# Relational graph attention with segmented edge softmax and node normalization

A Trainium2 kernel in raw Bass, and a series of changes to it. Each change is traced through the code, then its result is given.

PE projects node features into per-relation query and key/value tables while DVE sorts packed edge keys and derives gather indices. GpSimd then gathers edge rows into `ring_v`, in super-tiles of `SB` = 4 tiles of 128 edges. For each chunk of `PERC` = 8 super-tiles, `piece(s)` spreads a segmented softmax over the steps: DVE scans for maxima and sums, PE transposes through `bank[6]` and `bank[7]`, and ACT copies the results out and fills `alT`. `AHEAD` steps after scoring, ACT and DVE scale the ring rows by `alT`, and PE aggregates them with one-hot matmuls into windows that ACT places in `acc`. Semaphores counted per chunk, step or tile order the engines, and `Chain` makes an engine wait for its own results.

## The inputs

The reference program's inputs, by name, type and shape:

~~~text
x: float32 [6250, 256]
src: int32 [100000]
dst: int32 [100000]
edge_type_5: int32 [100000]
L0_gnn_Wq: float32 [5, 256, 256]
L0_gnn_bq: float32 [5, 256]
L0_gnn_Wk: float32 [5, 256, 256]
L0_gnn_bk: float32 [5, 256]
L0_gnn_Wv: float32 [5, 256, 256]
L0_gnn_bv: float32 [5, 256]
L0_gnn_bias: float32 [256]
~~~

## The kernel

This version passes the check below. Parts that the changes do not touch are left out, as marked.

~~~python
from contextlib import ExitStack
import concourse.bass as bass
from concourse import mybir
P = 128
def gnn_kernel(nc, x, src, dst, etype, Wq, bq, Wk, bk, Wv, bv, bias, out):
    f32, i32, u16, bf16 = mybir.dt.float32, mybir.dt.int32, mybir.dt.uint16, mybir.dt.bfloat16
    ALU, ACT, AX = mybir.AluOpType, mybir.ActivationFunctionType, mybir.AxisListType
    DVE, SPE, ACTE = mybir.EngineType.DVE, mybir.EngineType.SP, mybir.EngineType.Activation
    N, C = x.shape
    R = Wq.shape[0]
    H = 4
    D = C // H
    E = src.shape[0]
    KC = C // P
    NT = -(-N // P)
    LASTN = N - (NT - 1) * P
    SCALE = float(D) ** -0.5
    EPS = 1e-5
    BIG = 1.0e38
    UNITS = 3 * R
    QC = -(-R // 2)
    NOQ = NT * QC
    NO = NOQ + NT * R
    CH = 2 * C
    SRCS = 8192
    F = 1024
    FH = F // P
    T = 800
    FULL = E // T
    assert FULL * T == E and T + NT <= F and 96 < FULL <= P
    DUM = NT
    PAD = 1.9999998807907104
    HI = 8192
    DUMMY = R * SRCS
    G = 32
    NCK = -(-(E + P * NT) // (P * G))
    TT = NCK * G
    USED = -(-(E + P * NT) // P)
    SB = 4
    NSB = TT // SB
    PERC = G // SB
    AHEAD = 12
    LAG = AHEAD + 1
    ACT_TILES = SB - 1
    KL = 5
    KS = 22
    KSTEP = next(k for k in range(1, KS) if k * KL % KS == 1)
    QS = 3
    W = P + 3
    ACCW = P * NT
    N0MAX = P * NT
    assert TT - SB < USED <= TT
    RB = 32
    ROWS = -(-USED // FH)
    BLK = -(-(N * R + ROWS + ROWS * (RB - 1)) // (RB * P))
    NQ = BLK * RB
    EASE = 72
    assert F % RB == 0 and FH * P == F
    kv_tab = nc.dram_tensor("kv_tab", (R * N, 2 * C), f32).ap()
    q_tab = nc.dram_tensor("q_tab", (N * R, C), f32).ap()
    q_seg = nc.dram_tensor("q_seg", (NQ * P, C), f32).ap()
    seg_tab = nc.dram_tensor("seg_tab", (P * F // RB, RB), i32).ap()
    rel_tab = nc.dram_tensor("rel_tab", (P, F), bf16).ap()
    base_tab = nc.dram_tensor("base_tab", (P, FH), i32).ap()
    kv_rows = kv_tab.rearrange("(r n) c -> n r c", n=N)
    q_rows = q_tab.rearrange("(n r) c -> n r c", r=R)
    q_seg_rows = q_seg.rearrange("(b q i) c -> b i q c", q=P, i=RB)
    rel_rows = rel_tab.rearrange("p f -> (p f)")
    NET = []
    TURNS = []
    cur = 1
    def add_layer(kind, dist):
        nonlocal cur
        NET.append((kind, dist, 0, cur))
        NET.append((kind, dist, 1, cur))
        cur = 1 - cur
# ... lines 77 to 96 left out
    OS = None
    for o in range(NO):
# ... lines 99 to 108 left out
        elif OS is None and pe_at >= sort_at + 100:
            OS = o
    OA = QC * (OS // QC + 1)
    OP = OS - 3
    assert OP not in turn_at and OP > max(turn_at)
    Z = NOQ - 3
    assert OS < OA < NOQ and Z + 15 + NCK + 4 < NO, Z
    ctx = ExitStack()
    with ctx:
        def sb(name, shape, dt=f32):
            return ctx.enter_context(nc.sbuf_tensor(name, shape, dt))
        def sem(name):
            return ctx.enter_context(nc.semaphore(name))
# ... lines 122 to 131 left out
        XF = sb("XF", [P, NCK, P + 1], bf16)
        PEN = sb("PEN", [P, P + 1], bf16)
# ... lines 134 to 139 left out
        REGION = 34394
        region = sb("region", [P, REGION])
        top = 0
        def cut(words):
            nonlocal top
            top += words
            assert top <= REGION, top
            return region[:, top - words:top]
# ... lines 148 to 150 left out
        XS = 4
        x_sb = cut(XS * C).rearrange("p (s c) -> p s c", s=XS)
        stage_q = cut(2 * R * C).rearrange("p (s w) -> p s w", s=2)
        PQ = 13
# ... lines 155 to 178 left out
        XT = bits_i.rearrange("p k n -> p (k n)").bitcast(f32)[:, 0:TT + 1]
# ... lines 180 to 191 left out
        RING = SB * KS * C
# ... lines 193 to 197 left out
        CS = 2 * PERC
# ... lines 199 to 209 left out
        XQ = 8
# ... lines 211 to 231 left out
        sums = ctx.enter_context(nc.psum_tensor("sums", [P, 4, 512], f32))
        bank = [sums[:, i, :] for i in range(4)]
        pairs = ctx.enter_context(nc.psum_tensor("pairs", [P, 2, 512], f32))
        bank += [pairs[:, i, :] for i in range(2)]
        bank += [ctx.enter_context(nc.psum_tensor(f"bank{i}", [P, 512], f32)) for i in (6, 7)]
# ... lines 237 to 279 left out
            def __init__(self, eng, sem):
                self.eng, self.sem, self.n = eng, sem, 0
            def go(self, ins):
                self.n += 1
                ins.then_inc(self.sem, 1)
            def join(self):
                self.eng.wait_ge(self.sem, self.n)
            def __call__(self, ins):
                self.go(ins)
                self.join()
        def chunk(o):
            if o < NOQ:
                c0 = (o % QC) * CH
                return o // QC, 2 * R * C + c0, min(CH, R * C - c0)
            return (o - NOQ) // R, (o - NOQ) % R * CH, CH
        def wait_evicted(eng, o):
            if o < OA:
                eng.wait_ge(s_evA, o + 1)
            else:
                eng.wait_ge(s_evD, o - OA + 1)
        def gathered(s):
            return 16 * SB * (s // KL + 1) - (16 * (TT - USED) if s == NSB - 1 else 0)
        def spot(s):
            return KSTEP * s % KS
        def piece(s):
            c, k = (s + 1) // PERC - 1, (s + 1) % PERC
            return (c, k) if 0 <= c < NCK else (0, PERC)
        def done_chunks(j):
            done = (j - EASE) * (NO - NOQ) // NQ
            return NOQ - OA + done if done > 0 else 0
        def wait_pq_out(eng):
            for i in range(PQ):
                eng.wait_ge(s_pqout[i], 16 * len(range(i, NQ, PQ)))
        def nodes(t):
            return P if t < NT - 1 else LASTN
        def group(g):
            assert NT % 4 == 1
            k = min(4, NT - 4 * g)
            return (P if 4 * g + k < NT else LASTN), 4 * (g % 2), k
        def parts(t):
            return ((0, P),) if t < NT - 1 else ((0, LASTN // 16 * 16), (LASTN // 16 * 16, LASTN))
        block = ctx.enter_context(nc.Block())
        @block.gpsimd
        def _(pool):
            c = Chain(pool, s_pool)
            def diagonal(t, base, step):
                c(nc.gpsimd.memset(t[:], 0.0))
                c(nc.gpsimd.affine_select(out=t[:], in_=t[:], compare_op=ALU.not_equal, fill=1.0,
                                          base=base, pattern=[[step, P]], channel_multiplier=1))
# ... lines 329 to 351 left out
            pool.dma_start(rel_tab[:, :], rel_b[:]).then_inc(s_tabs, 16)
            pool.wait_ge(s_blocks, 1)
            pool.dma_start(base_tab[:, :], base_i[:]).then_inc(s_tabs, 16)
            pool.dma_start(seg_tab.rearrange("(p b) i -> p (b i)", p=P), place[:]).then_inc(s_tabs, 16)
# ... lines 356 to 358 left out
            for b in range(BLK):
                pool.indirect_dma_start(seg_list[:, b * RB:(b + 1) * RB], None, seg_tab,
                                        bass.IndirectOffsetOnAxis(ap=blk_i[:, b:b + 1], axis=0)).then_inc(s_list, 16)
            pool.wait_ge(s_list, 16 * BLK)
            pool.wait_ge(s_qout[0], 16 * (NT // 2 + 2))
# ... lines 364 to 373 left out
            for s in range(NSB):
                if s >= KS - KL:
                    pool.wait_ge(s_agg, SB * (s - KS + KL + 1))
                if s >= KL:
                    pool.wait_ge(s_mul, 2 * (s - KL + 1))
# ... lines 379 to 393 left out
        def _(sp):
            def load_x(t):
                n = nodes(t)
                sp.dma_start(x_sb[0:n, t % XS, :], x[t * P:t * P + n, :]).then_inc(s_x[t % XS], 16)
# ... lines 398 to 414 left out
            def keep_queries(j):
                sp.wait_ge(s_pq[j % PQ], 16 * (j // PQ + 1))
                sp.dma_start(q_seg_rows[j // RB, j % RB], pq[:, j % PQ, :]).then_inc(s_pqout[j % PQ], 16)
            for t in range(NT):
                if t + XS < NT:
# ... lines 420 to 443 left out
            def load_xf(t):
                for lo, hi in parts(t):
                    sp.dma_start(xf[lo:hi, t % XQ, :], x[t * P + lo:t * P + hi, :]).then_inc(s_xf[t % XQ], 16)
# ... lines 447 to 460 left out
        def _(pe):
            pe.wait_ge(s_const, 1)
            def turn_x(t):
                n = nodes(t)
                pe.wait_ge(s_x[t % XS], 16 * (t // XS + 1))
                if t > 0:
                    pe.wait_ge(s_xTc, t)
                for k in range(KC):
                    done = nc.tensor.transpose(bank[4][:, k * P:k * P + n], x_sb[0:n, t % XS, k * P:(k + 1) * P],
                                               ident[0:n, 0:n])
                done.then_inc(s_xT, 1)
# ... lines 472 to 482 left out
            def prefix():
                pe.wait_ge(s_nblk, 1)
                nc.tensor.matmul(bank[7][:, 0:1], tri[:], nblk[:], start=True, stop=True)
                nc.tensor.matmul(bank[7][:, P:2 * P], nblk[:].broadcast_to([P, P]), tri[:], start=True, stop=True
                                 ).then_inc(s_prefix, 1)
            def cast_rows():
                pe.wait_ge(s_node, 1)
                nc.tensor.matmul(bank[5][:, 0:512], sel0[:], nodef[:, 0:512], start=True, stop=True)
                nc.tensor.matmul(bank[6][:, 0:TT - 512], sel0[:], nodef[:, 512:TT], start=True, stop=True)
                for u, (who, whose, first) in enumerate(((sel0, segp[:, 1:], 0), (selL, segp[:, 1:], G - 1),
                                                         (sel0, nodef, 0), (selL, nodef, G - 1))):
                    done = nc.tensor.matmul(bank[7][:, u * NCK:(u + 1) * NCK], who[:], whose[:, first:TT:G],
                                            start=True, stop=True)
                done.then_inc(s_cast, 1)
            def shift_rows():
                pe.wait_ge(s_castc, 1)
                for b, lo, hi in ((5, 0, 512), (6, 512, TT)):
                    nc.tensor.matmul(bank[b][:, 0:hi - lo], shiftm[:], segp[:, lo + 1:hi + 1], start=True, stop=False)
                    done = nc.tensor.matmul(bank[b][:, 0:hi - lo], wrapm[:], segp[:, lo:hi], start=False, stop=True)
                done.then_inc(s_shift, 1)
            def turn_same(k):
                pe.wait_ge(s_rep, k + 1)
                if k >= 2:
                    pe.wait_ge(s_X, k - 1)
                b = bank[5 + k % 2]
                nc.tensor.transpose(b[:, 0:P], by_head[:, k % 2, :], ident[:])
                nc.tensor.transpose(b[:, P:P + 1], by_head_next[:, k % 2, :], ident[0:1, 0:1]).then_inc(s_XR, 1)
            pe.wait_ge(s_const, 2)
            turn_x(0)
            pe.wait_ge(s_b3, 48)
            for o in range(NO):
# ... lines 514 to 523 left out
                if o < OA:
                    nc.tensor.matmul(bank[o % 4][0:n, 0:w], ones3[0:3, 0:n],
                                     b3[0:3, c0 - 2 * R * C:c0 - 2 * R * C + w], start=True, stop=False)
                for k in range(KC):
                    done = nc.tensor.matmul(bank[o % 4][0:n, 0:w], acc[:, k, t * P:t * P + n],
                                            w_sb[:, k, :, :].rearrange("p u c -> p (u c)")[:, c0:c0 + w],
                                            start=(k == 0 and o >= OA), stop=(k == KC - 1))
# ... lines 531 to 541 left out
                if Z + 13 <= o < Z + 13 + NCK:
                    turn_same(o - Z - 13)
            def turn_rows(c, m):
                pe.wait_ge(s_ends, 2 * c + m + 1)
                for u, col in enumerate((ends[:, 0, P - 1:P], ends[:, 1, 0:1],
                                         anyc[:, c, 2 - 2 * m:3 - 2 * m], anyc[:, c, 3 - 2 * m:4 - 2 * m])):
                    done = nc.tensor.transpose(bank[7][0:1, u * P:(u + 1) * P], col, ident[:])
                done.then_inc(s_rowT, 1)
            def turn_carries(c, m):
                pe.wait_ge(s_cr, 2 * c + m + 1)
                nc.tensor.transpose(bank[7][:, 0:1], cfw[:, 0:P], ident[0:1, 0:1])
                nc.tensor.transpose(bank[7][:, 1:2], cbw[:, 1:P + 1], ident[0:1, 0:1]).then_inc(s_carT, 1)
            def weights_a(s):
                c, k = piece(s)
                if k == 1:
                    turn_rows(c, 0)
                if k == 3:
                    turn_carries(c, 1)
                if k == 4:
                    pe.wait_ge(s_al, c + 1)
                    nc.tensor.transpose(bank[6][:, P:2 * P], al[:], ident[:]).then_inc(s_aT, 1)
            def weights_b(s):
                c, k = piece(s)
                if k == 0:
                    pe.wait_ge(s_sc, s + 1)
                    nc.tensor.transpose(bank[6][:, 0:P], sc[:, c % 2, :, :].rearrange("p h g -> p (h g)"), ident[:]
                                        ).then_inc(s_ST, 1)
                if k == 1:
                    turn_carries(c, 0)
                if k == 2:
                    turn_rows(c, 1)
            def aggregate(q):
                pe.wait_ge(s_oh, q + 1)
                if q > 0:
                    pe.wait_ge(s_cols, q)
                for i in range(SB):
                    if i < ACT_TILES:
                        pe.wait_ge(s_pay, ACT_TILES * q + i + 1)
                    else:
                        pe.wait_ge(s_pay_dve, q + 1)
                    for h in range(2):
                        done = nc.tensor.matmul(bank[i][:, h * W:(h + 1) * W], ring_v[:, i, spot(q), h * P:(h + 1) * P],
                                                oneh[:, q % 2, i, :], start=True, stop=True)
                    done.then_inc(s_agg, 1)
            def lift(s):
                pe.wait_ge(s_gotq[s % QS], 16 * SB * (s // QS + 1))
                pe.wait_ge(s_oht, s + 1)
                for half in range(2):
                    if s > 0:
                        pe.wait_ge(s_mul, 2 * (s - 1) + half + 1)
                    for i in (2 * half, 2 * half + 1):
                        done = nc.tensor.matmul(qk[:, i, :], oht[:, s % 2, i * P:(i + 1) * P], qring[:, s % QS, i, :],
                                                start=True, stop=True)
                    done.then_inc(s_lift, 1)
# ... lines 596 to 639 left out
        def _(act):
# ... lines 641 to 646 left out
            def copy_xT(t):
                n = nodes(t)
                act.wait_ge(s_xT, t + 1)
                nc.scalar.copy(acc[:, :, t * P:t * P + n],
                               bank[4][:, 0:C].rearrange("p (k n) -> p k n", k=KC)[:, :, 0:n]).then_inc(s_xTc, 1)
            def evict(o):
# ... lines 653 to 659 left out
                to = stage_q[0:n, t % 2, c0 - 2 * R * C:c0 - 2 * R * C + w] if o < NOQ else stage[0:n, t % 2, c0:c0 + w]
                nc.scalar.copy(to, bank[o % 4][0:n, 0:w]).then_inc(s_evA, 1)
            def store_kv(t):
                last = NOQ + R * (t + 1) - 1
                if last - R + 1 < OA:
                    wait_evicted(act, min(last, OA - 1))
                if last >= OA:
                    wait_evicted(act, last)
                for lo, hi in parts(t):
                    act.dma_start(kv_rows[t * P + lo:t * P + hi, :, :],
                                  stage[lo:hi, t % 2, :].rearrange("p (r c) -> p r c", r=R)).then_inc(s_kvout[t % 2], 16)
            def repeat_heads(k):
                act.wait_ge(s_XT, 1)
                if k >= 2:
                    act.wait_ge(s_XR, k - 1)
                nc.scalar.copy(by_head_next[:, k % 2, :].rearrange("p (h g) -> p h g", h=H),
                               XT[0:1, k * G + 1:(k + 1) * G + 1].unsqueeze(1).broadcast_to([1, H, G]))
                nc.scalar.copy(by_head[:, k % 2, :].rearrange("p (h g) -> p h g", h=H),
                               XT[:, k * G:(k + 1) * G].unsqueeze(1).broadcast_to([P, H, G])).then_inc(s_rep, 1)
            copy_xT(0)
            for o in range(NO):
# ... lines 681 to 684 left out
                if o in turn_at and TURNS[turn_at[o]][1] == "toR":
                    m = turn_at[o]
                    act.wait_ge(s_turn, 2 * m + 1)
                    nc.scalar.copy(keys[1 - TURNS[m][2]][:, 512:1024], bank[6][:]).then_inc(s_back, 1)
                if Z + 13 <= o < Z + 13 + NCK:
                    k = o - Z - 13
                    act.wait_ge(s_XR, k + 1)
                    nc.scalar.copy(XF[:, k, :], bank[5 + k % 2][:, 0:P + 1]).then_inc(s_X, 1)
                if Z + 12 <= o < Z + 12 + NCK:
                    repeat_heads(o - Z - 12)
                if o > NOQ and (o - NOQ) % R == 0:
                    store_kv((o - NOQ) // R - 1)
            for r in range(R):
                wait_evicted(act, NO - R + r)
                for lo, hi in parts(NT - 1):
                    act.dma_start(kv_rows[(NT - 1) * P + lo:(NT - 1) * P + hi, r, :],
                                  stage[lo:hi, (NT - 1) % 2, r * CH:(r + 1) * CH]).then_inc(s_kvout[(NT - 1) % 2], 16)
            def move_rows(n):
                act.wait_ge(s_rowT, n)
                nc.scalar.copy(rows[:], bank[7][0:1, :].rearrange("p (d n) -> p d n", d=4)).then_inc(s_row, 1)
            def move_carries(n):
                act.wait_ge(s_carT, n)
                nc.scalar.copy(car[:], bank[7][:, 0:2]).then_inc(s_car, 1)
            def weights_a(s):
                c, k = piece(s)
                if k == 1:
                    move_rows(2 * c + 1)
                if k == 2:
                    act.wait_ge(s_d, c + 1)
                    nc.scalar.activation(x_ex[:], d_sb[:], ACT.Exp, scale=SCALE).then_inc(s_exp, 1)
                    nc.scalar.copy(recM[:, :, c], M_sb[:, 0:P:P - 1])
                if k == 3:
                    move_carries(2 * c + 2)
            def take_weights(s):
                c, k = piece(s)
                if k == 4:
                    act.wait_ge(s_D, c + 1)
                    nc.scalar.copy(recD[:, :, c], D_sb[:, 0:P:P - 1])
                    act.wait_ge(s_aT, c + 1)
                    if c > 0:
                        act.wait_ge(s_pay, ACT_TILES * PERC * c)
                        act.wait_ge(s_pay_dve, PERC * c)
                    nc.scalar.copy(alT[:], bank[6][:, P:2 * P].rearrange("p (h g) -> p h g", h=H)).then_inc(s_alT, 1)
            def weights_b(s):
                c, k = piece(s)
                if k == 0:
                    act.wait_ge(s_ST, c + 1)
                    nc.scalar.copy(S_sb[:], bank[6][:, 0:P]).then_inc(s_S, 1)
                if k == 1:
                    move_carries(2 * c + 1)
                if k == 2:
                    move_rows(2 * c + 2)
            def payload(q, i, pair):
                if i == 0 and pair == 0:
                    act.wait_ge(s_alT, q // PERC + 1)
                    act.wait_ge(s_got[q % KL], gathered(q))
                g = SB * (q % PERC) + i
                for h in (2 * pair, 2 * pair + 1):
                    done = nc.scalar.activation(ring_v[:, i, spot(q), h * D:(h + 1) * D],
                                                ring_v[:, i, spot(q), h * D:(h + 1) * D], ACT.Copy,
                                                scale=alT[:, h, g:g + 1])
                if pair == 1:
                    done.then_inc(s_pay, 1)
            def load_nodes(q):
                n = min(2, NSB - q)
                _, at = nc.values_load_multi_w_load_instructions(
                    n0i[0:1, q * SB:(q + n) * SB], engines=[ACTE], min_val=0, max_val=N0MAX,
                    skip_runtime_bounds_check_because="the program limits them")
                return at
            def place_window(q, i, at):
                t = q * SB + i
                act.wait_ge(s_agg, t + 1)
                if t > 0:
                    act.wait_ge(s_placed, t)
                nc.scalar.copy(acc[:, :, bass.ds(at[(q % 2) * SB + i] + 1, P)],
                               bank[i][:, 0:2 * W].rearrange("p (h n) -> p h n", h=2)[:, :, 0:P]).then_inc(s_placed, 1)
            def take_columns(q):
                if q % PERC == 0 and q >= CS:
                    act.wait_ge(s_acc, SB * (q - PERC))
                    act.wait_ge(s_recc, q // PERC - 1)
                nc.scalar.copy(cols[:, q % CS], sums[:, :, 0:2 * W].rearrange("p i (h n) -> p i h n", h=2)[:, :, :, P:W]
                               ).then_inc(s_cols, 1)
            act.wait_ge(s_ready, 1)
            at = None
            for s in range(NSB + LAG + 1):
                u, q = s - AHEAD, s - LAG
                pays, places = 0 <= u < NSB, q > 0
                for i in range(SB):
                    if places:
                        place_window(q - 1, i, at)
                    if pays and i < 3:
                        payload(u, i // 2, i % 2)
                    if i == 0 and s > 0:
                        weights_b(s - 1)
                if places:
                    take_columns(q - 1)
                weights_a(s)
                if pays:
                    for i, pair in ((1, 1), (2, 0), (2, 1)):
                        payload(u, i, pair)
                take_weights(s)
                if 0 <= q < NSB and q % 2 == 0:
                    at = load_nodes(q)
            act.wait_ge(s_r4, 1)
            nc.scalar.activation(w4[0:64, :], d4[0:64, :], ACT.Exp, scale=SCALE).then_inc(s_r5, 1)
            def normalize(t):
                n = nodes(t)
                act.wait_ge(s_norm, t // 4 + 1)
                if t >= 8:
                    act.wait_ge(s_of[t % 8], 16 * (t // 8))
                nc.scalar.activation(of[0:n, t % 8, :], ys[0:n, t % 8, :], ACT.Identity,
                                     bias=shift[0:n, t % 8:t % 8 + 1], scale=rstd[0:n, t % 8:t % 8 + 1]
                                     ).then_inc(s_o, 1)
# ... lines 798 to 805 left out
        def _(dve):
# ... lines 807 to 817 left out
            dve.wait_ge(s_const, 1)
            c.go(nc.vector.tensor_scalar(first[:, T:T + DUM, 1], dum_i[:], float(HI), None, ALU.add))
            c(nc.vector.tensor_scalar(part_i[:, 1:2], part_i[:, 0:1], 1, None, ALU.bitwise_and))
            c.go(nc.vector.tensor_scalar(odd[:], part_i[:, 1:2], -2.0, 1.0, ALU.mult, ALU.add))
# ... lines 822 to 829 left out
            def sort_entry(e):
                kind, v, half, b = NET[e]
                if half == 0 and kind in ("flip", "half"):
                    dve.wait_ge(s_sort, e)
                if kind in ("flip", "half"):
                    a = keys[b].rearrange("p (q z m) -> p q z m", z=2, m=v)
                    to = keys[1 - b].rearrange("p (q z m) -> p q z m", z=2, m=v)
                    one, other_half = a[:, :, half, :], a[:, :, 1 - half, :]
                    if kind == "flip":
                        other_half = a[:, :, 1 - half, ::-1]
                    back = [m for m in range(len(TURNS)) if TURNS[m][0] == e - half and TURNS[m][1] == "toR"]
                    if back:
                        dve.wait_ge(s_turn, 2 * back[0] + 2)
                        dve.wait_ge(s_back, len([m for m in TURNS[0:back[0] + 1] if m[1] == "toR"]))
                        one, other_half = bank[5][:].unsqueeze(1), a[:, :, 1, :]
                    nc.vector.tensor_tensor(to[:, :, half, :], one, other_half,
                                            ALU.max if half else ALU.min).then_inc(s_sort, 1)
                else:
                    m = [u for u in range(len(TURNS)) if TURNS[u][0] == e - half and TURNS[u][1] != "toR"][0]
                    dve.wait_ge(s_turn, 2 * m + half + 1)
                    ps = bank[5 + half][:].rearrange("p (f n) -> p f n", n=P)
                    if kind == "sign":
                        nc.vector.tensor_tensor(keys[1 - b].rearrange("p (f n) -> p f n", n=P)[:, 4 * half:4 * half + 4, :],
                                                ps, signs[:, v, :].unsqueeze(1).broadcast_to([P, 4, P]), ALU.mult
                                                ).then_inc(s_sort, 1)
                    else:
                        nc.vector.tensor_copy(cT.rearrange("e (p f) -> e f p", f=FH)[:, 4 * half:4 * half + 4, :], ps
                                              ).then_inc(s_sort, 1)
            def indices(step):
                two = cT.bitcast(u16).rearrange("p (f z) -> p f z", z=2)
                if step == 0:
                    dve.wait_ge(s_sort, len(NET))
                    c.go(nc.vector.tensor_scalar(real[:], two[:, 0:TT, 0], float(DUMMY), None, ALU.is_lt))
                    c(nc.vector.tensor_scalar(segi[:], cT.bitcast(i32)[:, 0:TT], 13, 0xFFFF,
                                              ALU.logical_shift_right, ALU.bitwise_and))
                if step == 1:
                    c.go(nc.vector.memset(segp[:, 0:1], -1.0))
                    c.go(nc.vector.tensor_copy(lof[:], two[:, 0:TT, 0]))
                    c.go(nc.vector.tensor_copy(segp[:, 1:TT + 1], segi[:]))
                    c(nc.vector.tensor_scalar(segi[:], segi[:], 7, None, ALU.bitwise_and))
                if step == 2:
                    c(nc.vector.tensor_copy(nrel[:], segi[:]))
                    c.go(nc.vector.tensor_scalar(nodef[:], two[:, 0:TT, 1], -float(HI), None, ALU.add))
                    c(nc.vector.scalar_tensor_tensor(out=lof[:], in0=nrel[:], scalar=-float(SRCS - N), in1=lof[:],
                                                     op0=ALU.mult, op1=ALU.add))
                if step == 3:
                    c(nc.vector.tensor_tensor(kvidx[:], lof[:], real[:], ALU.mult))
                if step == 4:
                    nc.vector.tensor_scalar(nodef[:], nodef[:], float(P * NT), None, ALU.min).then_inc(s_node, 1)
                    dve.wait_ge(s_node, 1)
                    c(nc.vector.tensor_scalar(n0i[:], nodef[0:1, :], float(N0MAX), None, ALU.min))
                rel = lof
                if step == 7:
                    dve.wait_ge(s_cast, 1)
                    c.go(nc.vector.scalar_tensor_tensor(out=rel[:, 0:512], in0=bank[5][:], scalar=float(N0MAX),
                                                        in1=nodef[:, 0:512], op0=ALU.min, op1=ALU.subtract))
                    c.go(nc.vector.scalar_tensor_tensor(out=rel[:, 512:TT], in0=bank[6][:, 0:TT - 512],
                                                        scalar=float(N0MAX), in1=nodef[:, 512:TT], op0=ALU.min,
                                                        op1=ALU.subtract))
                    both = bank[7][:, 0:4 * NCK].rearrange("p (u c) -> p u c", u=4)
                    c.go(nc.vector.tensor_scalar(reci.rearrange("p (s c) -> p s c", s=2), both[0:1, 2:4, :],
                                                 float(ACCW - 2), None, ALU.min))
                    c(nc.vector.tensor_copy(same[:], both[:, 3, 0:NCK - 1]))
                    c.go(nc.vector.tensor_tensor(same[:], same[:], both[:, 2, 1:NCK], ALU.is_equal))
# ... lines 894 to 897 left out
                if step == 8:
                    head = recS[:, 0, 0:NCK].unsqueeze(2).broadcast_to([P, NCK, G])
                    c(nc.vector.tensor_tensor(is_head.rearrange("p (c g) -> p c g", g=G), seg3, head, ALU.is_equal))
                    c(nc.vector.tensor_tensor(is_head[:], is_head[:], real[:], ALU.mult))
                if step == 9:
                    tail = recS[:, 1, 0:NCK].unsqueeze(2).broadcast_to([P, NCK, G])
                    c(nc.vector.tensor_tensor(is_tail.rearrange("p (c g) -> p c g", g=G), seg3, tail, ALU.is_equal))
                    c(nc.vector.tensor_tensor(is_tail[:], is_tail[:], real[:], ALU.mult))
                if step == 10:
                    c(nc.vector.tensor_tensor(is_tail[:], is_tail[:], is_head[:], ALU.is_gt))
# ... lines 908 to 934 left out
            def ranks():
# ... lines 936 to 944 left out
                c.go(nc.vector.tensor_tensor(place[:], place[:], cum[:], ALU.subtract))
                c.go(nc.vector.tensor_scalar(base_l[:], cum[:, 0:F:P], 1.0, 0.0, ALU.subtract, ALU.max))
                c(nc.vector.tensor_scalar(cmp32[:], iota_f[:, 0:RB], float(RB), cum[:, F - 1:F], ALU.mult, ALU.is_lt))
                nc.vector.tensor_reduce(nblk[:], cmp32[:], AX.X, ALU.add).then_inc(s_nblk, 1)
                nc.vector.scalar_tensor_tensor(out=rel_b.rearrange("p (f n) -> p f n", n=P),
                                               in0=cum.rearrange("p (f n) -> p f n", n=P), scalar=1.0,
                                               in1=base_l.unsqueeze(2).broadcast_to([P, FH, P]), op0=ALU.subtract,
                                               op1=ALU.subtract).then_inc(s_ranks, 1)
                c(nc.vector.scalar_tensor_tensor(out=word[:], in0=seg_r[:], scalar=10, in1=place[:],
                                                 op0=ALU.logical_shift_left, op1=ALU.bitwise_or))
                c(nc.vector.tensor_scalar(seg_r[:], first_r[:], -1.0, None, ALU.mult))
                c(nc.vector.tensor_tensor(word[:], word[:], seg_r[:], ALU.bitwise_and))
                for k in range(10):
# ... lines 958 to 961 left out
                    c(nc.vector.tensor_tensor(word[:, 0:F - far], word[:, 0:F - far], moved[:, far:F], ALU.bitwise_or))
                c.go(nc.vector.tensor_scalar(place[:], word[:], 10, None, ALU.logical_shift_right))
                c(nc.vector.tensor_scalar(moved[:], word[:], 13, None, ALU.logical_shift_right))
                c(nc.vector.scalar_tensor_tensor(out=place[:], in0=moved[:], scalar=float(R - 8), in1=place[:],
                                                 op0=ALU.mult, op1=ALU.add))
                dve.wait_ge(s_prefix, 1)
                before, row = bank[7][:, 0:1], bank[7][:, P:2 * P].unsqueeze(1).broadcast_to([P, BLK, P])
                c.go(nc.vector.tensor_scalar(b32[:], before, float(RB), None, ALU.mult))
                c(nc.vector.tensor_scalar(bval[:], iota_f[:, 0:BLK], float(P), part_f[:, 0:1], ALU.mult, ALU.add))
                c.go(nc.vector.tensor_scalar(base_i[:], base_l[:], b32[:, 0:1], None, ALU.add))
                c(nc.vector.tensor_tensor(below[:], row, bval.unsqueeze(2).broadcast_to([P, BLK, P]), ALU.is_le))
                c(nc.vector.tensor_reduce(bcnt[:], below[:], AX.X, ALU.add))
                c(nc.vector.tensor_tensor(below[:], below[:], row, ALU.mult))
                c(nc.vector.tensor_reduce(bmax[:], below[:], AX.X, ALU.max))
                c(nc.vector.tensor_tensor(bval[:], bval[:], bmax[:], ALU.subtract))
                c(nc.vector.scalar_tensor_tensor(out=bval[:], in0=bcnt[:], scalar=float(F // RB), in1=bval[:],
                                                 op0=ALU.mult, op1=ALU.add))
                nc.vector.tensor_scalar(blk_i[:], bval[:], float(F // RB), float(P * F // RB - 1), ALU.subtract, ALU.min
                                        ).then_inc(s_blocks, 1)
            for e in range(len(NET)):
                sort_entry(e)
            dve.wait_ge(s_sort, len(NET))
            ranks()
            for step in range(4):
                indices(step)
            dve.wait_ge(s_b, 16 * 2 * R)
            dve.wait_ge(s_bq, 16 * R)
            for o in range(OS, NO):
                t, c0, w = chunk(o)
                n = nodes(t)
                if OA <= o < NOQ:
# ... lines 993 to 996 left out
                    nc.vector.tensor_tensor(stage_q[0:n, t % 2, q0:q0 + w], bank[o % 4][0:n, 0:w],
                                            bq_sb[0:n, q0:q0 + w], ALU.add).then_inc(s_evD, 1)
                if o >= NOQ:
                    if t >= 2 and c0 == 0:
                        dve.wait_ge(s_kvout[t % 2], 16 * (t // 2))
                    dve.wait_ge(s_proj, o + 1)
                    nc.vector.tensor_tensor(stage[0:n, t % 2, c0:c0 + w], bank[o % 4][0:n, 0:w],
                                            b_sb[0:n, c0:c0 + w], ALU.add).then_inc(s_evD, 1)
                if o >= Z + 4:
                    indices(o - Z)
# ... lines 1007 to 1014 left out
            c(nc.vector.memset(edge_rows[:], 0.0))
            nc.vector.memset(car[:], 0.0).then_inc(s_ready, 1)
            def turned_one_hot(s):
                dve.wait_ge(s_rel[s % QS], 16 * (s // QS + 1))
                if s >= 2:
                    dve.wait_ge(s_lift, 2 * (s - 1))
                nc.vector.tensor_scalar(oht[:, s % 2, :], bcr[:, s % QS, :], part_f[:, 0:1], None, ALU.is_equal
                                        ).then_inc(s_oht, 1)
# ... lines 1023 to 1031 left out
            def scores(s):
                dve.wait_ge(s_mul, 2 * s + 2)
                g = SB * (s % PERC)
                nc.vector.tensor_reduce(sc[:, (s // PERC) % 2, :, g:g + SB].rearrange("p h g -> p g h"),
                                        prod.rearrange("p i (h d) -> p i h d", h=H), AX.X, ALU.add).then_inc(s_sc, 1)
            def scans(to, data, flags, op, start):
                c.go(nc.vector.tensor_tensor_scan(to[:, 0, :], flags[:, 0:P], data[:], start[0], op[0], op[1]))
                return nc.vector.tensor_tensor_scan(to[:, 1, ::-1], flags[:, P:0:-1], data[:, ::-1], start[1],
                                                    op[0], op[1])
            def carries(k, m, op):
                dve.wait_ge(s_row, 2 * k + m + 1)
                c.go(nc.vector.tensor_tensor_scan(cfw[:, 1:P + 1], rows[:, 2, :], rows[:, 0, :], 0.0, op[0], op[1]))
                nc.vector.tensor_tensor_scan(cbw[:, P - 1::-1], rows[:, 3, ::-1], rows[:, 1, ::-1], 0.0, op[0], op[1]
                                             ).then_inc(s_cr, 1)
            peak, total = (ALU.add, ALU.max), (ALU.mult, ALU.add)
            def weights_a(s):
                k, age = piece(s)
                if age == 1:
                    c(nc.vector.tensor_scalar(PEN[:], XF[:, k, :], 1.0, BIG, ALU.subtract, ALU.mult))
                    dve.wait_ge(s_S, k + 1)
                    scans(ends, S_sb, PEN, peak, (-BIG, -BIG)).then_inc(s_ends, 1)
                if age == 2:
                    dve.wait_ge(s_car, 2 * k + 1)
                    c(scans(full, S_sb, PEN, peak, (car[:, 0:1], car[:, 1:2])))
                    c(nc.vector.tensor_tensor(M_sb[:], full[:, 0, :], full[:, 1, :], ALU.max))
                    nc.vector.tensor_tensor(d_sb[:], S_sb[:], M_sb[:], ALU.subtract).then_inc(s_d, 1)
                if age == 3:
                    carries(k, 1, total)
            def weights_b(s):
                k, age = piece(s)
                if age == 1:
                    carries(k, 0, peak)
                if age == 2:
                    dve.wait_ge(s_exp, k + 1)
                    scans(ends, x_ex, XF[:, k, :], total, (0.0, 0.0)).then_inc(s_ends, 1)
                if age == 3:
                    dve.wait_ge(s_car, 2 * k + 2)
                    c(scans(full, x_ex, XF[:, k, :], total, (car[:, 0:1], car[:, 1:2])))
                    c(nc.vector.tensor_tensor(D_sb[:], full[:, 0, :], full[:, 1, :], ALU.add))
                    nc.vector.tensor_tensor(D_sb[:], D_sb[:], x_ex[:], ALU.subtract).then_inc(s_D, 1)
                    dve.wait_ge(s_D, k + 1)
                    c(nc.vector.reciprocal(al[:], D_sb[:]))
                    nc.vector.tensor_tensor(al[:], al[:], x_ex[:], ALU.mult).then_inc(s_al, 1)
            def one_hot(q):
                if q >= 2:
                    dve.wait_ge(s_agg, SB * (q - 1))
                for i in range(SB):
                    t = q * SB + i
                    done = nc.vector.tensor_scalar(oneh[:, q % 2, i, :], iota_f[:, 1:W + 1], nrel[:, t:t + 1], None, ALU.is_equal)
                done.then_inc(s_oh, 1)
            def payload(q):
                dve.wait_ge(s_alT, q // PERC + 1)
                i = SB - 1
                g = SB * (q % PERC) + i
                v = ring_v[:, i, spot(q), :].rearrange("p (h d) -> p h d", h=H)
                nc.vector.tensor_tensor(v, v, alT[:, :, g:g + 1].broadcast_to([P, H, D]), ALU.mult).then_inc(s_pay_dve, 1)
            def sum_records(k):
                nc.vector.tensor_reduce(recT[:, :, :, k], cols[:, k % 2 * PERC:(k % 2 + 1) * PERC].rearrange(
                    "p s i h r -> p h r (s i)")[:, :, 0:2, :], AX.X, ALU.add).then_inc(s_recc, 1)
            def load_nodes(q):
                n = min(2, NSB - q)
                _, at = nc.values_load_multi_w_load_instructions(
                    n0i[0:1, q * SB:(q + n) * SB], engines=[DVE], min_val=0, max_val=N0MAX,
                    skip_runtime_bounds_check_because="the program limits them")
                return at
            def add_first(q, i, at):
                t, col = q * SB + i, at[(q % 2) * SB + i]
                if t > 0:
                    dve.wait_ge(s_acc, t)
                nc.vector.tensor_tensor(acc[:, :, bass.ds(col, 1)], acc[:, :, bass.ds(col, 1)],
                                        cols[:, q % CS, i, :, 2:3], ALU.add).then_inc(s_acc, 1)
            c(nc.vector.memset(acc[:, :, 0:1], 0.0))
            turned_one_hot(0)
            turned_one_hot(1)
            at = None
            for s in range(NSB + LAG + 2):
                u, q = s - AHEAD, s - LAG
# ... lines 1109 to 1152 left out
            c(nc.vector.tensor_reduce(mg4[0:64, :], mk[0:64], AX.X, ALU.max))
            nc.vector.tensor_tensor(d4[0:64, :], M4[0:64, :], mg4[0:64, :], ALU.subtract).then_inc(s_r4, 1)
            dve.wait_ge(s_r5, 1)
            nc.vector.tensor_tensor(dw4[0:64, :], w4[0:64, :], D4[0:64, :], ALU.mult).then_inc(s_r6, 1)
# ... lines 1157 to 1171 left out
            def add_record(j, at, width, values):
                if j > 0:
                    dve.wait_ge(s_racc, j)
                nc.vector.tensor_tensor(acc[:, :, bass.ds(at, width)], acc[:, :, bass.ds(at, width)], values, ALU.add
                                        ).then_inc(s_racc, 1)
# ... lines 1177 to 1202 left out
            def scale(g):
                n, lo, k = group(g)
                dve.wait_ge(s_var, 4 * g + k)
                dve.wait_ge(s_std, g + 1)
                c(nc.vector.reciprocal(rstd[0:n, lo:lo + k], std[0:n, lo:lo + k]))
                nc.vector.scalar_tensor_tensor(out=shift[0:n, lo:lo + k], in0=mv[0:n, lo:lo + k, 0], scalar=-1.0,
                                               in1=rstd[0:n, lo:lo + k], op0=ALU.mult, op1=ALU.mult).then_inc(s_norm, 1)
# ... lines 1210 to 1214 left out
_INS = ["x", "src", "dst", "edge_type_5", "L0_gnn_Wq", "L0_gnn_bq", "L0_gnn_Wk", "L0_gnn_bk", "L0_gnn_Wv",
        "L0_gnn_bv", "L0_gnn_bias"]
def kernel(**inputs):
# ... lines 1218 to 1222 left out
    args = [nc.dram_tensor(n, a.shape, mybir.dt.from_np(a.dtype), kind="ExternalInput").ap()
            for n, a in arrays.items()]
    out = nc.dram_tensor("out_0", inputs["x"].shape, mybir.dt.float32, kind="ExternalOutput").ap()
# ... lines 1226 to 1228 left out
~~~

## The check

Each version is built for the chip and then run in the instruction-level simulator with its race detector on. The run must end, and the outputs must be finite and agree with the reference within bounds. A version can fail by a data race (a PSUM bank conflict among them), a semaphore race, a deadlock, NaN or inf, wrong values, a read of memory that it has not written, or a refusal by the build. The simulator fills memory that was never written with NaN and refuses most reads of bytes that still belong to an earlier tile.

## Change 1, to the kernel above

This one passes the check and is taken as given; some later changes start from it.

~~~diff
--- before.py
+++ after.py
@@ -39,11 +39,11 @@
     SB = 4
     NSB = TT // SB
     PERC = G // SB
-    AHEAD = 12
+    AHEAD = 13
     LAG = AHEAD + 1
     ACT_TILES = SB - 1
     KL = 5
-    KS = 22
+    KS = 23
     KSTEP = next(k for k in range(1, KS) if k * KL % KS == 1)
     QS = 3
     W = P + 3
@@ -556,10 +556,7 @@
                 if k == 1:
                     turn_rows(c, 0)
                 if k == 3:
-                    turn_carries(c, 1)
-                if k == 4:
-                    pe.wait_ge(s_al, c + 1)
-                    nc.tensor.transpose(bank[6][:, P:2 * P], al[:], ident[:]).then_inc(s_aT, 1)
+                    turn_rows(c, 1)
             def weights_b(s):
                 c, k = piece(s)
                 if k == 0:
@@ -568,8 +565,11 @@
                                         ).then_inc(s_ST, 1)
                 if k == 1:
                     turn_carries(c, 0)
-                if k == 2:
-                    turn_rows(c, 1)
+                if k == 3:
+                    turn_carries(c, 1)
+                if k == 5:
+                    pe.wait_ge(s_al, c + 1)
+                    nc.tensor.transpose(bank[6][:, P:2 * P], al[:], ident[:]).then_inc(s_aT, 1)
             def aggregate(q):
                 pe.wait_ge(s_oh, q + 1)
                 if q > 0:
@@ -714,17 +714,10 @@
                     nc.scalar.activation(x_ex[:], d_sb[:], ACT.Exp, scale=SCALE).then_inc(s_exp, 1)
                     nc.scalar.copy(recM[:, :, c], M_sb[:, 0:P:P - 1])
                 if k == 3:
-                    move_carries(2 * c + 2)
-            def take_weights(s):
-                c, k = piece(s)
+                    move_rows(2 * c + 2)
                 if k == 4:
                     act.wait_ge(s_D, c + 1)
                     nc.scalar.copy(recD[:, :, c], D_sb[:, 0:P:P - 1])
-                    act.wait_ge(s_aT, c + 1)
-                    if c > 0:
-                        act.wait_ge(s_pay, ACT_TILES * PERC * c)
-                        act.wait_ge(s_pay_dve, PERC * c)
-                    nc.scalar.copy(alT[:], bank[6][:, P:2 * P].rearrange("p (h g) -> p h g", h=H)).then_inc(s_alT, 1)
             def weights_b(s):
                 c, k = piece(s)
                 if k == 0:
@@ -732,8 +725,16 @@
                     nc.scalar.copy(S_sb[:], bank[6][:, 0:P]).then_inc(s_S, 1)
                 if k == 1:
                     move_carries(2 * c + 1)
-                if k == 2:
-                    move_rows(2 * c + 2)
+                if k == 3:
+                    move_carries(2 * c + 2)
+            def take_weights(s):
+                c, k = piece(s)
+                if k == 6:
+                    act.wait_ge(s_aT, c + 1)
+                    if c > 0:
+                        act.wait_ge(s_pay, ACT_TILES * PERC * c)
+                        act.wait_ge(s_pay_dve, PERC * c)
+                    nc.scalar.copy(alT[:], bank[6][:, P:2 * P].rearrange("p (h g) -> p h g", h=H)).then_inc(s_alT, 1)
             def payload(q, i, pair):
                 if i == 0 and pair == 0:
                     act.wait_ge(s_alT, q // PERC + 1)
@@ -772,6 +773,8 @@
                 for i in range(SB):
                     if places:
                         place_window(q - 1, i, at)
+                    if i == 0:
+                        take_weights(s)
                     if pays and i < 3:
                         payload(u, i // 2, i % 2)
                     if i == 0 and s > 0:
@@ -782,7 +785,6 @@
                 if pays:
                     for i, pair in ((1, 1), (2, 0), (2, 1)):
                         payload(u, i, pair)
-                take_weights(s)
                 if 0 <= q < NSB and q % 2 == 0:
                     at = load_nodes(q)
             act.wait_ge(s_r4, 1)
@@ -873,7 +875,9 @@
                     c(nc.vector.scalar_tensor_tensor(out=lof[:], in0=nrel[:], scalar=-float(SRCS - N), in1=lof[:],
                                                      op0=ALU.mult, op1=ALU.add))
                 if step == 3:
-                    c(nc.vector.tensor_tensor(kvidx[:], lof[:], real[:], ALU.mult))
+                    c(nc.vector.tensor_tensor(lof[:], lof[:], nodef[:], ALU.subtract))
+                    c(nc.vector.tensor_tensor(lof[:], lof[:], real[:], ALU.mult))
+                    c(nc.vector.tensor_tensor(kvidx[:], lof[:], nodef[:], ALU.add))
                 if step == 4:
                     nc.vector.tensor_scalar(nodef[:], nodef[:], float(P * NT), None, ALU.min).then_inc(s_node, 1)
                     dve.wait_ge(s_node, 1)
~~~

## Change 2, on top of change 1

~~~diff
--- before.py
+++ after.py
@@ -785,6 +785,7 @@
                 if pays:
                     for i, pair in ((1, 1), (2, 0), (2, 1)):
                         payload(u, i, pair)
+                take_weights(s)
                 if 0 <= q < NSB and q % 2 == 0:
                     at = load_nodes(q)
             act.wait_ge(s_r4, 1)
@@ -875,9 +876,7 @@
                     c(nc.vector.scalar_tensor_tensor(out=lof[:], in0=nrel[:], scalar=-float(SRCS - N), in1=lof[:],
                                                      op0=ALU.mult, op1=ALU.add))
                 if step == 3:
-                    c(nc.vector.tensor_tensor(lof[:], lof[:], nodef[:], ALU.subtract))
-                    c(nc.vector.tensor_tensor(lof[:], lof[:], real[:], ALU.mult))
-                    c(nc.vector.tensor_tensor(kvidx[:], lof[:], nodef[:], ALU.add))
+                    c(nc.vector.tensor_tensor(kvidx[:], lof[:], real[:], ALU.mult))
                 if step == 4:
                     nc.vector.tensor_scalar(nodef[:], nodef[:], float(P * NT), None, ALU.min).then_inc(s_node, 1)
                     dve.wait_ge(s_node, 1)
@@ -980,8 +979,14 @@
                 c(nc.vector.tensor_tensor(bval[:], bval[:], bmax[:], ALU.subtract))
                 c(nc.vector.scalar_tensor_tensor(out=bval[:], in0=bcnt[:], scalar=float(F // RB), in1=bval[:],
                                                  op0=ALU.mult, op1=ALU.add))
-                nc.vector.tensor_scalar(blk_i[:], bval[:], float(F // RB), float(P * F // RB - 1), ALU.subtract, ALU.min
-                                        ).then_inc(s_blocks, 1)
+                per = F // RB
+                c(nc.vector.tensor_scalar(b32[:], part_f[:, 0:1], float(ROWS), 1.0 - ROWS * per, ALU.is_ge, ALU.mult))
+                c(nc.vector.scalar_tensor_tensor(out=b32[:], in0=part_f[:, 0:1], scalar=float(per), in1=b32[:],
+                                                 op0=ALU.mult, op1=ALU.add))
+                c.go(nc.vector.tensor_scalar(bcnt[:], bval[:], float((ROWS + 1) * per), None, ALU.is_lt))
+                c(nc.vector.tensor_scalar(bval[:], bval[:], float(per), b32[:, 0:1], ALU.subtract, ALU.subtract))
+                c(nc.vector.tensor_tensor(bval[:], bval[:], bcnt[:], ALU.mult))
+                nc.vector.tensor_scalar(blk_i[:], bval[:], b32[:, 0:1], None, ALU.add).then_inc(s_blocks, 1)
             for e in range(len(NET)):
                 sort_entry(e)
             dve.wait_ge(s_sort, len(NET))
@@ -1060,22 +1065,23 @@
                     c(nc.vector.tensor_tensor(M_sb[:], full[:, 0, :], full[:, 1, :], ALU.max))
                     nc.vector.tensor_tensor(d_sb[:], S_sb[:], M_sb[:], ALU.subtract).then_inc(s_d, 1)
                 if age == 3:
-                    carries(k, 1, total)
+                    dve.wait_ge(s_exp, k + 1)
+                    scans(ends, x_ex, XF[:, k, :], total, (0.0, 0.0)).then_inc(s_ends, 1)
+                if age == 4:
+                    dve.wait_ge(s_car, 2 * k + 2)
+                    c(scans(full, x_ex, XF[:, k, :], total, (car[:, 0:1], car[:, 1:2])))
+                    c(nc.vector.tensor_tensor(D_sb[:], full[:, 0, :], full[:, 1, :], ALU.add))
+                    nc.vector.tensor_tensor(D_sb[:], D_sb[:], x_ex[:], ALU.subtract).then_inc(s_D, 1)
+                if age == 5:
+                    dve.wait_ge(s_D, k + 1)
+                    c(nc.vector.reciprocal(al[:], D_sb[:]))
+                    nc.vector.tensor_tensor(al[:], al[:], x_ex[:], ALU.mult).then_inc(s_al, 1)
             def weights_b(s):
                 k, age = piece(s)
                 if age == 1:
                     carries(k, 0, peak)
-                if age == 2:
-                    dve.wait_ge(s_exp, k + 1)
-                    scans(ends, x_ex, XF[:, k, :], total, (0.0, 0.0)).then_inc(s_ends, 1)
                 if age == 3:
-                    dve.wait_ge(s_car, 2 * k + 2)
-                    c(scans(full, x_ex, XF[:, k, :], total, (car[:, 0:1], car[:, 1:2])))
-                    c(nc.vector.tensor_tensor(D_sb[:], full[:, 0, :], full[:, 1, :], ALU.add))
-                    nc.vector.tensor_tensor(D_sb[:], D_sb[:], x_ex[:], ALU.subtract).then_inc(s_D, 1)
-                    dve.wait_ge(s_D, k + 1)
-                    c(nc.vector.reciprocal(al[:], D_sb[:]))
-                    nc.vector.tensor_tensor(al[:], al[:], x_ex[:], ALU.mult).then_inc(s_al, 1)
+                    carries(k, 1, total)
             def one_hot(q):
                 if q >= 2:
                     dve.wait_ge(s_agg, SB * (q - 1))
~~~

The change adds a `take_weights(s)` call after the payloads, restores the product form of `kvidx`, computes `blk_i` with per-partition fallback rows, and spreads DVE's softmax steps over ages 3 to 5. Two things are to be checked: whether `s_alT` counts and `alT` writes stay ordered against DVE's `payload` reads, and whether every fallback in `blk_i` selects a `seg_tab` row holding valid indices.

`piece(13)` gives chunk 0, `k == 6`, so ACT's step 13 calls `take_weights` twice: at `i == 0`, and after the last `payload`. Each call copies `bank[6][:, P:2 * P]` into `alT` and increments `s_alT`. Between them six `payload` calls for u = 0 read `scale=alT[:, h, g:g + 1]`. The second call waits only on `s_aT`, already 1; its waits on `s_pay` and `s_pay_dve` stand under `if c > 0`. Its write of `alT` therefore follows ACT's own reads, from tile 0, head 0 on, with nothing waiting for them to complete.

The rewritten values are the same `al` transpose, so this overlap alone would not alter a chip's result. The count is a second fault: `s_alT` is 2 after chunk 0, which releases DVE's `payload(8)` before chunk 1's weights. That belongs to step 21, so step 13 comes first.

For `blk_i`, `FULL` of at least 97 makes `ROWS` at least 76. The fallbacks, 32p or 32(p - `ROWS`) + 1, stay inside the first `ROWS` partitions of `seg_tab`, so this place holds.

Verdict: it fails with a data race.

Result: the version failed with a data race.

~~~text
RaceCondition: Single-core race (core 0)
WRITE(region) without proper synchronization with prior op READ(region) which is Activation instruction #356, but this WRITE is only synchronized with Activation instructions through #355.
Prior Instruction I-19756 : ACT Activation wait:S[s_got0]>=64 out=[dt.float32@region_set:[[34394, 128], [1, 64]]] in=[dt.float32@region_set:[[34394, 128], [1, 64]], 0, dt.float32@region_set+26264:[[34394, 128], [1, 1]], 0] func=ActivationFunctionType.Copy 
Current Instruction I-19769 : ACT TensorCopy wait:S[s_aT]>=1 out=[dt.float32@region_set+26264:[[34394, 128], [1, 128]]] in=[dt.float32@bank6_set+128:[[512, 128], [1, 128]]]  update:S[s_alT]++1
~~~

## Change 3, on top of change 1

~~~diff
--- before.py
+++ after.py
@@ -980,8 +980,14 @@
                 c(nc.vector.tensor_tensor(bval[:], bval[:], bmax[:], ALU.subtract))
                 c(nc.vector.scalar_tensor_tensor(out=bval[:], in0=bcnt[:], scalar=float(F // RB), in1=bval[:],
                                                  op0=ALU.mult, op1=ALU.add))
-                nc.vector.tensor_scalar(blk_i[:], bval[:], float(F // RB), float(P * F // RB - 1), ALU.subtract, ALU.min
-                                        ).then_inc(s_blocks, 1)
+                per = F // RB
+                c(nc.vector.tensor_scalar(b32[:], part_f[:, 0:1], float(ROWS), 1.0 - ROWS * per, ALU.is_ge, ALU.mult))
+                c(nc.vector.scalar_tensor_tensor(out=b32[:], in0=part_f[:, 0:1], scalar=float(per), in1=b32[:],
+                                                 op0=ALU.mult, op1=ALU.add))
+                c.go(nc.vector.tensor_scalar(bcnt[:], bval[:], float((ROWS + 1) * per), None, ALU.is_lt))
+                c(nc.vector.tensor_scalar(bval[:], bval[:], float(per), b32[:, 0:1], ALU.subtract, ALU.subtract))
+                c(nc.vector.tensor_tensor(bval[:], bval[:], bcnt[:], ALU.mult))
+                nc.vector.tensor_scalar(blk_i[:], bval[:], b32[:, 0:1], None, ALU.add).then_inc(s_blocks, 1)
             for e in range(len(NET)):
                 sort_entry(e)
             dve.wait_ge(s_sort, len(NET))
@@ -1060,22 +1066,23 @@
                     c(nc.vector.tensor_tensor(M_sb[:], full[:, 0, :], full[:, 1, :], ALU.max))
                     nc.vector.tensor_tensor(d_sb[:], S_sb[:], M_sb[:], ALU.subtract).then_inc(s_d, 1)
                 if age == 3:
-                    carries(k, 1, total)
+                    dve.wait_ge(s_exp, k + 1)
+                    scans(ends, x_ex, XF[:, k, :], total, (0.0, 0.0)).then_inc(s_ends, 1)
+                if age == 4:
+                    dve.wait_ge(s_car, 2 * k + 2)
+                    c(scans(full, x_ex, XF[:, k, :], total, (car[:, 0:1], car[:, 1:2])))
+                    c(nc.vector.tensor_tensor(D_sb[:], full[:, 0, :], full[:, 1, :], ALU.add))
+                    nc.vector.tensor_tensor(D_sb[:], D_sb[:], x_ex[:], ALU.subtract).then_inc(s_D, 1)
+                if age == 5:
+                    dve.wait_ge(s_D, k + 1)
+                    c(nc.vector.reciprocal(al[:], D_sb[:]))
+                    nc.vector.tensor_tensor(al[:], al[:], x_ex[:], ALU.mult).then_inc(s_al, 1)
             def weights_b(s):
                 k, age = piece(s)
                 if age == 1:
                     carries(k, 0, peak)
-                if age == 2:
-                    dve.wait_ge(s_exp, k + 1)
-                    scans(ends, x_ex, XF[:, k, :], total, (0.0, 0.0)).then_inc(s_ends, 1)
                 if age == 3:
-                    dve.wait_ge(s_car, 2 * k + 2)
-                    c(scans(full, x_ex, XF[:, k, :], total, (car[:, 0:1], car[:, 1:2])))
-                    c(nc.vector.tensor_tensor(D_sb[:], full[:, 0, :], full[:, 1, :], ALU.add))
-                    nc.vector.tensor_tensor(D_sb[:], D_sb[:], x_ex[:], ALU.subtract).then_inc(s_D, 1)
-                    dve.wait_ge(s_D, k + 1)
-                    c(nc.vector.reciprocal(al[:], D_sb[:]))
-                    nc.vector.tensor_tensor(al[:], al[:], x_ex[:], ALU.mult).then_inc(s_al, 1)
+                    carries(k, 1, total)
             def one_hot(q):
                 if q >= 2:
                     dve.wait_ge(s_agg, SB * (q - 1))
~~~

The change computes `blk_i` with per-partition fallback rows instead of a clamp and spreads DVE's second scans, denominator and `al` over ages 3 to 5. Two things are to be checked: whether each DVE wait on `s_exp`, `s_row` and `s_car` is met by PE and ACT steps that do not wait on later DVE work, and whether fallback `blk_i` rows of `seg_tab` hold valid indices.

ACT's loop runs `weights_b(s - 1)`, then `weights_a(s)`; the chain at ages 1 and 2 forces the same order on DVE, and at age 1 it forces `weights_a` before `weights_b` of one slot on PE. At age 3 DVE waits for `s_exp`, given by ACT at `k == 2`, and raises `s_ends` to 2k + 2. `turn_rows(c, 1)` and `move_rows(2 * c + 2)` follow in that slot. In `weights_b` at 3, `carries(k, 1, total)`, `turn_carries(c, 1)` and `move_carries(2 * c + 2)` follow in turn. Age 4 takes `s_car` and raises `s_D`; age 5 raises `s_al` for PE's `k == 5` and ACT's `k == 6`. Every wait names an earlier link, and the same-slot handoffs already occur at 1 and 2. Chunk 0's `al` is made in `weights_a(12)`, one slot before either engine's `payload` for u = 0, and ACT's `take_weights` precedes its `payload` in step 13.

A fallback is 32p for p below `ROWS`, else 32(p - `ROWS`) + 1. `FULL` of at least 97 makes `ROWS` at least 76, so p - `ROWS` is at most 51: all rows lie in the first `ROWS` partitions of the 4096-row `seg_tab`, written whole from `place`. `word` was masked by `first_r`, so an entry is a segment code, turned into a `q_tab` row, or zero, meaning row 0.

Verdict: it passes the check.

Result: the version passed the check.

## Change 4, to the kernel above

~~~diff
--- before.py
+++ after.py
@@ -556,10 +556,7 @@
                 if k == 1:
                     turn_rows(c, 0)
                 if k == 3:
-                    turn_carries(c, 1)
-                if k == 4:
-                    pe.wait_ge(s_al, c + 1)
-                    nc.tensor.transpose(bank[6][:, P:2 * P], al[:], ident[:]).then_inc(s_aT, 1)
+                    turn_rows(c, 1)
             def weights_b(s):
                 c, k = piece(s)
                 if k == 0:
~~~

The change replaces PE's `turn_carries(c, 1)` and `al` transpose in `weights_a` with `turn_rows(c, 1)` at `k == 3`, leaving `weights_b` and the other engines as they are. Two things are to be checked: whether `s_carT` and `s_aT` reach the counts that `move_carries` and `take_weights` await, and whether `s_rowT` and `bank[7]` stay matched with `move_rows` for every chunk.

`move_carries` awaits `s_carT` at `2 * c + 1` and `2 * c + 2`, but `turn_carries` is now called once per chunk, from `weights_b` at `k == 1`. `take_weights` awaits `s_aT` at `c + 1`, and the transpose that raised it is gone. ACT would stall at `move_carries(2)` in chunk 0.

`turn_rows(c, 1)` now runs twice: `weights_b` keeps it at `k == 2` and `weights_a` adds it at `k == 3`. In chunk 0 both calls wait only for `s_ends` of 2. The first raises `s_rowT` to 2, and ACT's `move_rows(2)` reads `bank[7][0:1, :]`. The second finds `s_ends` already 2 and writes `bank[7][0:1, 0:P]`, with no wait tied to `s_row`, which marks that read's end. The removed `turn_carries` had waited on `s_cr`, which DVE raises after `s_row`.

The Trainium skill's page "PSUM — Partial Sum Buffer" states that two engines on one bank and quadrant at once raise a collision error. This read stands before `move_carries(2)` on ACT and PE needs nothing from ACT's stall, so the conflict is met before the missing counts.

Verdict: it fails with a data race.

Result: the version failed with a data race.

~~~text
PsumBankConflict: PSUM bank conflict (core 0): PE WRITE(bank7) and the earlier Activation READ(bank7) both use PSUM bank 7, partitions 0-31, and nothing orders them: the earlier instruction is Activation instruction #352 and engine PE is only synchronized with Activation instructions through #350. Two engines may not access one 2048-byte PSUM bank within the same 32-partition quadrant at the same time, reads included and whether or not their bytes overlap (here partitions 0-0 on Activation and 0-0 on PE): the bank is one single-ported RAM per partition and the hardware does not arbitrate. On trn2 the NEFF runs to completion and NRT reports TRAINIUM_NC_ERROR_TYPE_PSUM_COLLISION (NRT_EXEC_COMPLETED_WITH_ERR, code 1004), a colliding read can return corrupted data and a colliding Activation or DVE write is mostly dropped; measured for every pairing of a PE write, an Activation read or write and a DVE read or write in one block, clean across quadrants and across banks. Order the two with a semaphore wait, or put them on different banks. (neuron-cc's scheduler fences such pairs, in a pass concourse does not run; Tile serializes the accesses to each PSUM bank.)
[cut]
~~~
